# A change to a kernel

A Trainium2 kernel in raw Bass. Each change is traced through the code before it is run; then its result is given, and at the end why.

## The inputs

From the reference program:

~~~python
kernel_name = 'mk_xattn_ffn_d1_seqx_r8_b68cb5'
~~~

The reference program's inputs, by name, type and shape:

~~~text
x: float32 [8, 256, 128]
ctx_1024: float32 [8, 256, 128]
L0_xattn_W_Q: float32 [128, 128]
L0_xattn_W_K: float32 [128, 128]
L0_xattn_W_V: float32 [128, 128]
L0_xattn_W_O: float32 [128, 128]
L0_ffn_Wr: float32 [128, 8]
L0_ffn_br: float32 [8]
L0_ffn_W1: float32 [8, 128, 256]
L0_ffn_b1: float32 [8, 256]
L0_ffn_W2: float32 [8, 256, 128]
L0_ffn_b2: float32 [8, 128]
~~~

## The kernel

This version passes the check below. Parts that the changes do not touch are left out, as marked.

~~~python
from contextlib import ExitStack
import concourse.bass as bass
from concourse import mybir
F32 = mybir.dt.float32
F32R = mybir.dt.float32r
U32 = mybir.dt.uint32
ALU = mybir.AluOpType
ACT = mybir.ActivationFunctionType
AX = mybir.AxisListType
P = 128
EPS = 1e-5
def build(nc, x, ctx_t, w_attn, wr, br, w1, b1_t, w2, b2, out):
    B, S, D = x.shape
    H, DH = 8, D // 8
    E, HID = w1.shape[0], w1.shape[2]
    TT = S // P
    HC = HID // P
    PAIRS = H // 2
    UNITS = TT * TT
    HQ = H * P
    BANK = 512
    SCALE = float(DH) ** -0.5
    assert D == P and S == 256 and UNITS == 4
    with ExitStack() as stack:
        def sb(name, shape, dt=F32):
            return stack.enter_context(nc.sbuf_tensor(name, shape, dt))
        def ps(name, shape, dt=F32):
            return stack.enter_context(nc.psum_tensor(name, shape, dt))
        def sem(name):
            return stack.enter_context(nc.semaphore(name))
        ident = sb("ident", [P, P])
# ... lines 32 to 42 left out
        wr_parts = sb("wr_parts", [P, 2, E], F32R)
# ... lines 44 to 54 left out
        k_parts = sb("k_parts", [P, 2, S], F32R)
        k_stack = sb("k_stack", [P, PAIRS, S], F32R)
        q_stack = sb("q_stack", [P, PAIRS, 2, S], F32R)
        v_pad = sb("v_pad", [P, TT, H, 32])
        q_scratch = nc.dram_tensor("q_scratch", (P, 2, S), F32, kind="Internal").ap()
        k_scratch = nc.dram_tensor("k_scratch", (2, P, 2, S), F32, kind="Internal").ap()
        shift_m = sb("shift_m", [P, 2, P], F32R)
# ... lines 62 to 73 left out
        ln2_var = sb("ln2_var", [P, TT])
        ln2_rstd = sb("ln2_rstd", [P, TT])
        x1n = sb("x1n", [P, TT, D])
        x1T_hi = sb("x1T_hi", [P, S], F32R)
        x1T_lo = sb("x1T_lo", [P, S], F32R)
        logits_lo = sb("logits_lo", [P, TT, E])
        logits = sb("logits", [P, TT, E])
        top8 = sb("top8", [P, TT, 8])
# ... lines 82 to 88 left out
        chosen_exp = sb("chosen_exp", [P, TT, E])
        gate_sum = sb("gate_sum", [P, TT])
        gate_rcp = sb("gate_rcp", [P, TT])
        gates = sb("gates", [P, TT, E])
        gatesT = sb("gatesT", [E, S])
        hT = sb("hT", [P, 2, HC, S])
        acc = sb("acc", [P, TT, D])
# ... lines 96 to 99 left out
        misc_ps = ps("misc_ps", [P, BANK])
# ... lines 101 to 109 left out
        q_done, q_hi_made, q_lo_made, q_spilled = (
            sem("q_done"), sem("q_hi_made"), sem("q_lo_made"), sem("q_spilled"))
        k_done, k_hi_made, k_lo_made, k_spilled = (
            sem("k_done"), sem("k_hi_made"), sem("k_lo_made"), sem("k_spilled"))
        k_spilled2, k_stack_in, q_stack_in = sem("k_spilled2"), sem("k_stack_in"), sem("q_stack_in")
        v_done, v_taken = sem("v_done"), sem("v_taken")
# ... lines 116 to 120 left out
        av_done, heads_taken, wo_done, x1_made = (
            sem("av_done"), sem("heads_taken"), sem("wo_done"), sem("x1_made"))
        ln2_step, ln2_var_made, ln2_rstd_made, x1n_made = (
            sem("ln2_step"), sem("ln2_var_made"), sem("ln2_rstd_made"), sem("x1n_made"))
        x1T_done, x1T_hi_made, x1T_lo_made = sem("x1T_done"), sem("x1T_hi_made"), sem("x1T_lo_made")
        router_done, logits_made, router_step, rel_made, rel_exp_made, gates_made = (
            sem("router_done"), sem("logits_made"), sem("router_step"), sem("rel_made"),
            sem("rel_exp_made"), sem("gates_made"))
        gatesT_done, gatesT_taken, b2_done, b2_added = (
            sem("gatesT_done"), sem("gatesT_taken"), sem("b2_done"), sem("b2_added"))
        h_done, relu_made, y_done, gated, stored = (
            sem("h_done"), sem("relu_made"), sem("y_done"), sem("gated"), sem("stored"))
        ROUTER_STEPS = 9
        SUMS_BY_PE = UNITS - 1
        B2_AFTER = 1
        def wait(eng, semaphore, n):
            if not (isinstance(n, int) and n <= 0):
                eng.wait_ge(semaphore, n)
        def pipeline(eng, step):
            step(0, True, True, False, False)
            step(1, True, True, True, False)
            with eng.Fori(2, B - 1) as i:
                step(i, True, True, True, True)
            step(B - 1, True, False, True, True)
            step(B, False, False, True, True)
            step(B + 1, False, False, False, True)
        OLD = 3
        SLOTS = E
        def expert_up_at(slot, new, old):
            if slot < OLD:
                return (2, E - OLD + slot) if old else None
            return (1, slot - OLD) if new else None
# ... lines 153 to 156 left out
        def first_sum_ps(u):
            return (y_ps[:, 0, 0:P], y_ps[:, 1, 0:P], h_ps[:, 0:P])[u - 1]
        def two_banks(i):
            return isinstance(i, int) and i >= B
        def hidden(i, e):
            return score_ps[:, 0, 0:HC * S] if two_banks(i) and e % 2 else h_ps[:]
# ... lines 163 to 165 left out
            def load_tokens(b):
                wait(sp, xn_made, b)
                sp.dma_start(x_ln[:], x[b].rearrange("(t p) d -> p t d", p=P)).then_inc(x_ln_in, 16)
# ... lines 169 to 201 left out
            def step(i, attend, prepare, new, old):
                if prepare and new:
                    load_tokens(i + 1)
                    load_context(i + 1)
                if attend:
                    load_residual(i)
                if prepare and not new:
                    sp.dma_start(w1_sb[:], w1.rearrange("e d h -> d e h")).then_inc(w1_in, 16)
                if prepare:
                    spill_k(i + 1)
                    load_k_stack(i + 1)
                    spill_q(i + 1)
                    load_q_stack(i + 1)
                if prepare and not new:
                    sp.dma_start(w2_sb[:], w2.rearrange("e (c p) d -> p (e c) d", p=P)).then_inc(w2_in, 16)
                if old:
                    store(i - 2)
# ... lines 219 to 232 left out
            sp.wait_ge(stored, 16 * (B + 1))
        @block.tensor
        def _(pe):
            def transpose_tokens(b1, b2):
                if b1 is not None:
                    pe.wait_ge(xn_made, b1 + 1)
                    pe.wait_ge(k_hi_made, b1 + 1)
                    pe.wait_ge(k_lo_made, b1 + 1)
                if b2 is not None:
                    pe.wait_ge(x1n_made, b2 + 1)
                if b1 is not None:
                    for t in range(TT):
                        mm = nc.tensor.transpose(misc_ps[:, t * P:(t + 1) * P], xn[:, t, :], ident[:])
                    mm.then_inc(xnT_done, 1)
                if b2 is not None:
                    for t in range(TT):
                        mm = nc.tensor.transpose(misc_ps[:, S + t * P:S + (t + 1) * P], x1n[:, t, :], ident[:])
                    mm.then_inc(x1T_done, 1)
            def project_q(b):
                pe.wait_ge(xnT_taken, b + 1)
                nc.tensor.matmul(misc_ps[:, 0:S], w_qkvo[:, 0, :], xnT[:], start=True, stop=True).then_inc(q_done, 1)
            def project_k(b):
                pe.wait_ge(ctx_in, 16 * (b + 1))
                wait(pe, v_taken, b)
                wait(pe, heads_taken, b - 1)
                nc.tensor.matmul(misc_ps[:, S:2 * S], w_qkvo[:, 1, :], ctxT_in[:], start=True, stop=True).then_inc(k_done, 1)
            def project_v(b):
                for t in range(TT):
                    mm = nc.tensor.matmul(misc_ps[:, S + t * P:S + (t + 1) * P], ctxT_in[:, t * P:(t + 1) * P],
                                          w_qkvo[:, 2, :], start=True, stop=True)
                mm.then_inc(v_done, 1)
            def scores(b, u):
                n, kt, qt = UNITS * b + u, u // TT, u % TT
                if u == 0:
                    pe.wait_ge(k_stack_in, 32 * (b + 1))
                    pe.wait_ge(q_stack_in, 64 * (b + 1))
                wait(pe, exp_made, n - 1)
                for j in range(PAIRS):
                    mm = nc.tensor.matmul(
                        score_ps[:, u % 2, 2 * j * P:(2 * j + 2) * P], k_stack[:, j, kt * P:(kt + 1) * P],
                        q_stack[:, j, :, qt * P:(qt + 1) * P], start=(j % 2 == 0), stop=True,
                        skip_group_check=True)
                mm.then_inc(scores_done, 1)
            def subtract_max(b, u):
                pe.wait_ge(max_made, UNITS * b + u + 1)
                m4 = shift_m[:, u % 2, :].unsqueeze(1).to_broadcast([P, BANK // P, P])
                for half in range(2):
                    mm = nc.tensor.matmul(score_ps[:, u % 2, half * BANK:(half + 1) * BANK], neg_ident[:], m4,
                                          start=False, stop=True, skip_group_check=True)
                    if u == UNITS - 2 and half == 0:
                        mm.then_inc(stacks_free, 16)
                mm.then_inc(shifted, 1)
            def wait_for_b2_or_q(i, prepare, new):
                if new:
                    pe.wait_ge(b2_added, i)
                elif prepare:
                    pe.wait_ge(q_hi_made, i + 2)
                    pe.wait_ge(q_lo_made, i + 2)
            def attend_values(b):
                pe.wait_ge(attn0_made, b + 1)
                pe.wait_ge(attn_made, (UNITS - 1) * (b + 1))
                pe.wait_ge(v_taken, b + 1)
                for odd in range(2):
                    for kt in range(TT):
                        for g in range(PAIRS):
                            h = 2 * g + odd
                            mm = nc.tensor.matmul(misc_ps[32 * g:32 * g + 32, 0:S], v_pad[:, kt, h, :],
                                                  attn[:, kt, h, :], start=(odd == 0 and kt == 0),
                                                  stop=(odd == 1 and kt == TT - 1))
                mm.then_inc(av_done, 1)
            def project_out(b, attend):
                pe.wait_ge(heads_taken, b + 1)
                if attend:
                    pe.wait_ge(v_taken, b + 2)
                for t in range(TT):
                    mm = nc.tensor.matmul(misc_ps[:, t * P:(t + 1) * P], headsT[:, t * P:(t + 1) * P],
                                          w_qkvo[:, 3, :], start=True, stop=True)
                mm.then_inc(wo_done, 1)
            def route(b):
                if isinstance(b, int) and b == 0:
                    pe.wait_ge(wr_hi_made, 1)
                    pe.wait_ge(wr_lo_made, 1)
                for t in range(TT):
                    at = S + 2 * t * E
                    nc.tensor.matmul(misc_ps[:, at:at + 2 * E], x1T_hi[:, t * P:(t + 1) * P],
                                     wr_parts[:].rearrange("p k e -> p (k e)"), start=True, stop=True,
                                     skip_group_check=True)
                    mm = nc.tensor.matmul(misc_ps[:, at:at + E], x1T_lo[:, t * P:(t + 1) * P], wr_parts[:, 0, :],
                                          start=False, stop=True, skip_group_check=True)
                mm.then_inc(router_done, 1)
            def project_q_and_route(b1, b2):
                if b2 is not None:
                    pe.wait_ge(x1T_hi_made, b2 + 1)
                    pe.wait_ge(x1T_lo_made, b2 + 1)
                if b1 is not None:
                    project_q(b1)
                if b2 is not None:
                    route(b2)
            def transpose_gates(b, prepare):
                pe.wait_ge(gates_made, b + 1)
                if prepare:
                    pe.wait_ge(q_hi_made, b + 3)
                    pe.wait_ge(q_lo_made, b + 3)
                for t in range(TT):
                    mm = nc.tensor.transpose(misc_ps[0:E, t * P:(t + 1) * P], gates[:, t, :], ident[:])
                mm.then_inc(gatesT_done, 1)
            def gated_b2(b):
                pe.wait_ge(gatesT_taken, b + 1)
                for t in range(TT):
                    mm = nc.tensor.matmul(misc_ps[:, t * P:(t + 1) * P], gatesT[:, t * P:(t + 1) * P], b2_sb[:],
                                          start=True, stop=True)
                mm.then_inc(b2_done, 1)
            def expert_up(i, b, e):
                n = E * b + e
                if e == 0:
                    pe.wait_ge(x1T_hi_made, b + 1)
                    pe.wait_ge(x1T_lo_made, b + 1)
                if e == 0 and isinstance(b, int) and b == 0:
                    pe.wait_ge(w1_hi_made, 2)
# ... lines 352 to 355 left out
                else:
                    wait(pe, relu_made, n)
                for c in range(HC):
                    for k, (w, xt) in enumerate(((w1_lo, x1T_hi), (w1_hi, x1T_lo), (w1_hi, x1T_hi))):
                        mm = nc.tensor.matmul(hidden(i, e)[:, c * S:(c + 1) * S], w[:, e, c * P:(c + 1) * P], xt[:],
                                              start=(k == 0), stop=(k == 2))
                mm.then_inc(h_done, 1)
            def expert_down(b, e):
                n = E * b + e
                if e == 0 and isinstance(b, int) and b == 0:
                    pe.wait_ge(w2_in, 16)
                pe.wait_ge(relu_made, n + 1)
                wait(pe, gated, n - 1)
                for t in range(TT):
                    for c in range(HC):
                        mm = nc.tensor.matmul(y_ps[:, e % 2, t * D:(t + 1) * D], hT[:, e % 2, c, t * P:(t + 1) * P],
                                              w2_sb[:, e * HC + c, :], start=(c == 0), stop=(c == HC - 1))
                mm.then_inc(y_done, 1)
            def up(i, slot, new, old):
                if at := expert_up_at(slot, new, old):
                    expert_up(i, i - at[0], at[1])
            def down(i, slot, new, old):
                if at := expert_down_at(slot, new, old):
                    expert_down(i - at[0], at[1])
            def head_sum(b, u):
                n = UNITS * b + u
                pe.wait_ge(exp_made, n + 1)
                pe.wait_ge(sum_made, n)
                for h in range(H):
                    mm = nc.tensor.matmul(first_sum_ps(u), ident[:], e_sb[:, u, h * P:(h + 1) * P],
                                          start=(h == 0), stop=(h == H - 1))
                mm.then_inc(sum_made, 1)
            def first_step():
                project_k(1)
                subtract_max(0, 0)
                subtract_max(0, 1)
                transpose_tokens(1, None)
                scores(0, 2)
                project_q_and_route(1, None)
                scores(0, 3)
                subtract_max(0, 2)
                head_sum(0, 1)
                subtract_max(0, 3)
                head_sum(0, 2)
                wait_for_b2_or_q(0, True, False)
                project_v(1)
                head_sum(0, 3)
                attend_values(0)
                scores(1, 0)
                scores(1, 1)
            def step(i, attend, prepare, new, old):
                if prepare and not new:
                    first_step()
                    return
                f = i - 1 if new else None
                coming = i + 1 if prepare else None
                up(i, 0, new, old)
                if prepare:
                    project_k(i + 1)
                if new:
                    project_out(f, attend)
                if attend:
                    subtract_max(i, 0)
                down(i, 0, new, old)
                up(i, 1, new, old)
                if attend:
                    scores(i, 2)
                    subtract_max(i, 1)
                down(i, 1, new, old)
                up(i, 2, new, old)
                if attend:
                    scores(i, 3)
                transpose_tokens(coming, f)
                down(i, 2, new, old)
                if attend:
                    subtract_max(i, 2)
                project_q_and_route(coming, f)
                up(i, 3, new, old)
                if attend:
                    subtract_max(i, 3)
                down(i, 3, new, old)
                up(i, 4, new, old)
                down(i, 4, new, old)
                up(i, 5, new, old)
                if new:
                    transpose_gates(f, prepare)
                down(i, 5, new, old)
                up(i, 6, new, old)
                if new:
                    gated_b2(f)
                down(i, 6, new, old)
                up(i, 7, new, old)
                if prepare:
                    scores(i + 1, 0)
                wait_for_b2_or_q(i, prepare, new)
                if prepare:
                    project_v(i + 1)
                down(i, 7, new, old)
                if attend:
                    attend_values(i)
                if prepare:
                    scores(i + 1, 1)
            pe.wait_ge(ident_made, 1)
            pe.wait_ge(wq_in, 16)
            project_k(0)
            transpose_tokens(0, None)
            project_q(0)
            pe.wait_ge(q_hi_made, 1)
            pe.wait_ge(q_lo_made, 1)
            project_v(0)
            scores(0, 0)
            scores(0, 1)
            pe.wait_ge(neg_ident_made, 1)
# ... lines 469 to 471 left out
        def _(act):
            def take(dst, src, done, b, made):
                act.wait_ge(done, b + 1)
                nc.scalar.activation(dst, src, ACT.Copy).then_inc(made, 1)
# ... lines 476 to 480 left out
            def take_q_hi(b, new):
                if new:
                    act.wait_ge(router_done, b - 1)
                wait(act, q_spilled, 16 * b)
                take(q_parts[:, 0, :], misc_ps[:, 0:S], q_done, b, q_hi_made)
            def take_k_hi(b, new):
                if new:
                    act.wait_ge(x1_made, b - 1)
                wait(act, k_spilled, 16 * b)
                take(k_parts[:, 0, :], misc_ps[:, S:2 * S], k_done, b, k_hi_made)
            def take_v(b):
                wait(act, av_done, b)
                if isinstance(b, int) and b == 0:
                    act.wait_ge(v_zeroed, 1)
                dst = v_pad[:].rearrange("p k (j o) (a d) -> p (k j) (o a) d", o=2, d=DH)[:, :, 0:4:3, :]
                take(dst, misc_ps[:, S:2 * S].rearrange("p (n o d) -> p n o d", o=2, d=DH), v_done, b, v_taken)
            def exponentiate(b, u):
                n = UNITS * b + u
                act.wait_ge(shifted, n + 1)
                if u == 0:
                    wait(act, attn0_made, b)
                else:
                    wait(act, attn_made, (UNITS - 1) * (b - 1) + u)
                nc.scalar.activation(e_sb[:, u, :], score_ps[:, u % 2, :], ACT.Exp, scale=SCALE).then_inc(exp_made, 1)
            def invert_sum(b, u):
                n = UNITS * b + u
                act.wait_ge(sum_made, n + 1)
                src = first_sum_ps(u) if isinstance(b, int) and b == 0 and u > 0 else e_sum[:, u, :]
                nc.scalar.activation(log_sum[:, u, :], src, ACT.Ln).then_inc(log_made, 1)
                act.wait_ge(log_made, n + 1)
                nc.scalar.activation(e_rcp[:, u, :], log_sum[:, u, :], ACT.Exp, scale=-1.0).then_inc(rcp_made, 1)
            def take_heads(b):
                wait(act, wo_done, b)
                take(headsT[:], misc_ps[:, 0:S], av_done, b, heads_taken)
            def take_x1T_hi(b):
                wait(act, h_done, E * b)
                take(x1T_hi[:], misc_ps[:, S:2 * S], x1T_done, b, x1T_hi_made)
            def router_exp(b):
                act.wait_ge(rel_made, b + 1)
                nc.scalar.activation(rel_exp[:], rel[:], ACT.Exp).then_inc(rel_exp_made, 1)
            def take_gatesT(b):
                wait(act, b2_done, b)
                take(gatesT[:], misc_ps[0:E, 0:S], gatesT_done, b, gatesT_taken)
            def relu(i, b, e):
# ... lines 525 to 531 left out
            def relu_at(i, slot, new, old):
                if up := expert_up_at(slot, new, old):
                    relu(i, i - up[0], up[1])
            def first_step():
                take_k_hi(1, False)
                exponentiate(0, 0)
                exponentiate(0, 1)
                take_xnT(1, False)
                exponentiate(0, 2)
                take_q_hi(1, False)
                invert_sum(0, 0)
                exponentiate(0, 3)
                invert_sum(0, 1)
                invert_sum(0, 2)
                invert_sum(0, 3)
                split_w1()
                take_heads(0)
                take_v(1)
            def step(i, attend, prepare, new, old):
                if prepare and not new:
                    first_step()
                    return
                f = i - 1
                relu_at(i, 0, new, old)
                if attend:
                    exponentiate(i, 0)
                relu_at(i, 1, new, old)
                if prepare:
                    take_k_hi(i + 1, new)
                if attend:
                    exponentiate(i, 1)
                if prepare:
                    take_xnT(i + 1, new)
                if new:
                    take_x1T_hi(f)
                relu_at(i, 2, new, old)
                if attend:
                    exponentiate(i, 2)
                if prepare:
                    take_q_hi(i + 1, new)
                relu_at(i, 3, new, old)
                if attend:
                    exponentiate(i, 3)
                if new:
                    router_exp(f)
                relu_at(i, 4, new, old)
                if attend:
                    invert_sum(i, 0)
                    invert_sum(i, 1)
                relu_at(i, 5, new, old)
                if new:
                    take_gatesT(f)
                if attend:
                    invert_sum(i, 2)
                relu_at(i, 6, new, old)
                if attend:
                    invert_sum(i, 3)
                relu_at(i, 7, new, old)
                if prepare:
                    take_v(i + 1)
                if attend:
                    take_heads(i)
            def split_w1():
                act.wait_ge(w1_in, 16)
                for half in range(0, E, E // 2):
                    nc.scalar.activation(w1_hi[:, half:half + E // 2, :], w1_sb[:, half:half + E // 2, :],
                                         ACT.Copy).then_inc(w1_hi_made, 1)
# ... lines 599 to 606 left out
        def _(dve):
# ... lines 608 to 611 left out
            def norm_vars(b1, b2):
                if b1 is not None:
                    dve.wait_ge(ln1_step, 2 * b1 + 1)
                if b2 is not None:
                    dve.wait_ge(x1_made, b2 + 1)
                    norm_stats(x1, ln2_stats, ln2_step)
                if b1 is not None:
                    for t in range(TT):
                        op = nc.vector.bn_aggr(ln1_mv[:, t, :], ln1_stats[:, t, :])
                    op.then_inc(ln1_step, 1)
                    dve.wait_ge(ln1_step, 2 * b1 + 2)
                    if b2 is not None:
                        dve.wait_ge(ln2_step, 2 * b2 + 1)
                    nc.vector.tensor_scalar(ln1_var[:], ln1_mv[:, :, 1], EPS, None, ALU.add).then_inc(ln1_var_made, 1)
                if b2 is not None:
                    if b1 is None:
                        dve.wait_ge(ln2_step, 2 * b2 + 1)
                    for t in range(TT):
                        op = nc.vector.bn_aggr(ln2_mv[:, t, :], ln2_stats[:, t, :])
                    op.then_inc(ln2_step, 1)
                    dve.wait_ge(ln2_step, 2 * b2 + 2)
                    nc.vector.tensor_scalar(ln2_var[:], ln2_mv[:, :, 1], EPS, None, ALU.add).then_inc(ln2_var_made, 1)
# ... lines 634 to 636 left out
            def add_residual(b):
                dve.wait_ge(wo_done, b + 1)
                dve.wait_ge(x_res_in, 16 * (b + 1))
                wait(dve, gated, E * b - E + 1)
                nc.vector.tensor_tensor(x1[:].rearrange("p t d -> p (t d)"), misc_ps[:, 0:S],
                                        x_res[:].rearrange("p t d -> p (t d)"), ALU.add).then_inc(x1_made, 1)
            def ln2_end(b):
                dve.wait_ge(ln2_rstd_made, b + 1)
                wait(dve, x1T_done, b)
                for t in range(TT):
                    op = nc.vector.tensor_scalar(x1n[:, t, :], x1[:, t, :], ln2_mv[:, t, 0:1], ln2_rstd[:, t:t + 1],
                                                 ALU.subtract, ALU.mult)
                op.then_inc(x1n_made, 1)
            def low_part(dst, half, hi, hi_made, b, made):
                dve.wait_ge(hi_made, b + 1)
                nc.vector.tensor_tensor(dst, misc_ps[:, half * S:(half + 1) * S], hi.bitcast(F32), ALU.subtract).then_inc(made, 1)
            def q_lo(b):
                low_part(q_parts[:, 1, :], 0, q_parts[:, 0, :], q_hi_made, b, q_lo_made)
            def k_lo(b):
                low_part(k_parts[:, 1, :], 1, k_parts[:, 0, :], k_hi_made, b, k_lo_made)
            def x1T_low(b):
                wait(dve, h_done, E * b)
                low_part(x1T_lo[:], 1, x1T_hi[:], x1T_hi_made, b, x1T_lo_made)
            def head_max(b, u):
                dve.wait_ge(scores_done, UNITS * b + u + 1)
                nc.vector.tensor_reduce(shift_m[:, u % 2, :], score_ps[:, u % 2, :].rearrange("p (h q) -> p q h", h=H),
                                        AX.X, ALU.max).then_inc(max_made, 1)
            def normalize(b, u):
                kt, qt = u // TT, u % TT
                dve.wait_ge(rcp_made, UNITS * b + u + 1)
                if u == 1:
                    wait(dve, av_done, b)
                nc.vector.tensor_tensor(attn[:, kt, :, qt * P:(qt + 1) * P],
                                        e_sb[:, u, :].rearrange("p (h q) -> p h q", h=H),
                                        e_rcp[:, u, :].unsqueeze(1).to_broadcast([P, H, P]),
                                        ALU.mult).then_inc(attn_made, 1)
            def take_logits(b, prepare):
                dve.wait_ge(router_done, b + 1)
                if prepare:
                    dve.wait_ge(q_hi_made, b + 3)
                parts = misc_ps[:, S:S + 2 * TT * E].rearrange("p (t k e) -> p t k e", k=2, e=E)
                nc.vector.tensor_tensor(logits_lo[:], parts[:, :, 1, :], br_sb[:].unsqueeze(1).to_broadcast([P, TT, E]),
                                        ALU.add).then_inc(logits_lo_made, 1)
                dve.wait_ge(logits_lo_made, b + 1)
                nc.vector.tensor_tensor(logits[:], parts[:, :, 0, :], logits_lo[:], ALU.add).then_inc(logits_made, 1)
            def choose_experts(b):
                at = ROUTER_STEPS * b
                for t in range(TT):
                    op = nc.vector.max(top8[:, t, :], logits[:, t, :])
                op.then_inc(router_step, 1)
                dve.wait_ge(router_step, at + 1)
                nc.vector.tensor_tensor(rel[:], logits[:], top8[:, :, 0:1].to_broadcast([P, TT, E]),
                                        ALU.subtract).then_inc(rel_made, 1)
                for t in range(TT):
                    op = nc.vector.max_index(top8_at[:, t, :], top8[:, t, :], logits[:, t, :])
                op.then_inc(router_step, 1)
                dve.wait_ge(router_step, at + 2)
                nc.vector.tensor_copy(top8_at_f[:], top8_at[:]).then_inc(router_step, 1)
                dve.wait_ge(router_step, at + 3)
                for n, place in enumerate((first, second)):
                    nc.vector.tensor_tensor(place[:], iota8[:].unsqueeze(1).to_broadcast([P, TT, E]),
                                            top8_at_f[:, :, n:n + 1].to_broadcast([P, TT, E]),
                                            ALU.is_equal).then_inc(router_step, 1)
                dve.wait_ge(router_step, at + 5)
                nc.vector.tensor_tensor(chosen[:], first[:], second[:], ALU.add).then_inc(router_step, 1)
            def make_gates(b):
                at = ROUTER_STEPS * b
                dve.wait_ge(rel_exp_made, b + 1)
                dve.wait_ge(router_step, at + 6)
                nc.vector.tensor_tensor(chosen_exp[:], rel_exp[:], chosen[:], ALU.mult).then_inc(router_step, 1)
                dve.wait_ge(router_step, at + 7)
                nc.vector.tensor_reduce(gate_sum[:], chosen_exp[:], AX.X, ALU.add).then_inc(router_step, 1)
                dve.wait_ge(router_step, at + 8)
                nc.vector.reciprocal(gate_rcp[:], gate_sum[:]).then_inc(router_step, 1)
                dve.wait_ge(router_step, at + 9)
                nc.vector.tensor_tensor(gates[:], chosen_exp[:], gate_rcp[:].unsqueeze(2).to_broadcast([P, TT, E]),
                                        ALU.mult).then_inc(gates_made, 1)
            def add_expert(b, e):
                n = E * b + e
                dve.wait_ge(y_done, n + 1)
                wait(dve, gated, n)
                if e == 0:
                    dve.wait_ge(gates_made, b + 1)
                if e == B2_AFTER + 1:
                    dve.wait_ge(b2_added, b + 1)
                if e == E - 1:
                    dve.wait_ge(stored, 16 * (b + 1))
                src = x1 if e == 0 else acc
                dst = y_out if e == E - 1 else acc
                for t in range(TT):
                    op = nc.vector.scalar_tensor_tensor(out=dst[:, t, :], in0=y_ps[:, e % 2, t * D:(t + 1) * D],
                                                        scalar=gates[:, t, e:e + 1], in1=src[:, t, :],
                                                        op0=ALU.mult, op1=ALU.add)
                op.then_inc(gated, 1)
            def add_b2(b):
                dve.wait_ge(b2_done, b + 1)
                dve.wait_ge(gated, E * b + B2_AFTER + 1)
                nc.vector.tensor_tensor(acc[:].rearrange("p t d -> p (t d)"), misc_ps[:, 0:S],
                                        acc[:].rearrange("p t d -> p (t d)"), ALU.add).then_inc(b2_added, 1)
            def step(i, attend, prepare, new, old):
                if prepare and not new:
                    first_step()
                    return
                f, g = i - 1, i - 2
                if attend:
                    head_max(i, 1)
                if prepare:
                    ln1_begin(i + 1)
                if new:
                    add_residual(f)
                norm_vars(i + 1 if prepare else None, f if new else None)
                if old:
                    add_expert(g, 4)
                if prepare:
                    k_lo(i + 1)
                if new:
                    ln2_end(f)
                if attend:
                    head_max(i, 2)
                if old:
                    add_expert(g, 5)
                if new:
                    x1T_low(f)
                if attend:
                    head_max(i, 3)
                if old:
                    add_expert(g, 6)
                if new:
                    take_logits(f, prepare)
                    dve.wait_ge(logits_made, f + 1)
                if prepare:
                    q_lo(i + 1)
                if new:
                    choose_experts(f)
                if old:
                    add_expert(g, 7)
                if new:
                    make_gates(f)
                    add_expert(f, 0)
                if attend:
                    normalize(i, 1)
                if new:
                    add_expert(f, 1)
                if attend:
                    normalize(i, 2)
                if new:
                    add_b2(f)
                if attend:
                    normalize(i, 3)
                if new:
                    add_expert(f, 2)
                    add_expert(f, 3)
                if prepare:
                    head_max(i + 1, 0)
            def first_step():
                head_max(0, 1)
                k_lo(1)
                head_max(0, 2)
                head_max(0, 3)
                q_lo(1)
                normalize(0, 1)
                normalize(0, 2)
                normalize(0, 3)
                head_max(1, 0)
# ... lines 801 to 833 left out
            def ln1_rstd_of(b):
                rstd(b, ln1_var, ln1_var_made, ln1_rstd, ln1_rstd_made)
# ... lines 836 to 841 left out
            def head_sum(b, u):
                n = UNITS * b + u
                at = 0 if isinstance(n, int) and n == 0 else 2 * (n - SUMS_BY_PE)
                pool.wait_ge(exp_made, n + 1)
                e = e_sb[:, u, :]
                nc.gpsimd.tensor_tensor(half_sum[:], e[:, 0:HQ // 2], e[:, HQ // 2:HQ], ALU.add).then_inc(sum_step, 1)
                pool.wait_ge(sum_step, at + 1)
                nc.gpsimd.tensor_tensor(quarter_sum[:], half_sum[:, 0:HQ // 4], half_sum[:, HQ // 4:HQ // 2],
                                        ALU.add).then_inc(sum_step, 1)
                pool.wait_ge(sum_step, at + 2)
                if isinstance(n, int) and n == UNITS:
                    pool.wait_ge(sum_made, n)
                nc.gpsimd.tensor_tensor(e_sum[:, u, :], quarter_sum[:, 0:P], quarter_sum[:, P:2 * P],
                                        ALU.add).then_inc(sum_made, 1)
            def normalize(b, u, made):
                kt, qt = u // TT, u % TT
                pool.wait_ge(rcp_made, UNITS * b + u + 1)
                wait(pool, av_done, b)
                nc.gpsimd.tensor_tensor(attn[:, kt, :, qt * P:(qt + 1) * P],
                                        e_sb[:, u, :].rearrange("p (h q) -> p h q", h=H),
                                        e_rcp[:, u, :].unsqueeze(1).to_broadcast([P, H, P]),
                                        ALU.mult).then_inc(made, 1)
            def step(i, attend, prepare, new, old):
                if prepare and not new:
                    first_step()
                    return
                f = i - 1
                if prepare:
                    centre(i + 1)
                if new:
                    rstd(f, ln2_var, ln2_var_made, ln2_rstd, ln2_rstd_made)
                if prepare:
                    ln1_rstd_of(i + 1)
                    ln1_end(i + 1)
                if attend:
                    head_sum(i, 0)
                    head_sum(i, 1)
                    head_sum(i, 2)
                    head_sum(i, 3)
                    normalize(i, 0, attn0_made)
            def first_step():
                head_sum(0, 0)
                normalize(0, 0, attn0_made)
                for half in range(2):
                    pool.wait_ge(w1_hi_made, half + 1)
                    part = slice(half * E // 2, (half + 1) * E // 2)
                    nc.gpsimd.tensor_tensor(w1_lo[:, part, :], w1_sb[:, part, :], w1_hi[:, part, :].bitcast(F32),
                                            ALU.subtract).then_inc(w1_lo_made, 1)
# ... lines 890 to 902 left out
def kernel(x, ctx_1024, L0_xattn_W_Q, L0_xattn_W_K, L0_xattn_W_V, L0_xattn_W_O, L0_ffn_Wr, L0_ffn_br,
# ... lines 904 to 907 left out
    E, HID = L0_ffn_b1.shape
# ... lines 909 to 922 left out
    for name, a in given.items():
        a = np.ascontiguousarray(a)
        arrays[f"in_{name}"] = a
        args.append(nc.dram_tensor(f"in_{name}", a.shape, mybir.dt.from_np(a.dtype), kind="ExternalInput").ap())
    shape = tuple(np.asarray(x).shape)
    args.append(nc.dram_tensor("out_y", shape, F32, kind="ExternalOutput").ap())
# ... lines 929 to 932 left out
~~~

## The check

Each version is built for the chip and then run in the instruction-level simulator with its race detector on. The run must end, and the outputs must be finite and agree with the reference within bounds. A version can fail by a data race, a semaphore race, a deadlock, NaN or inf, wrong values, a read of memory that it has not written, or a refusal by the build. The simulator fills memory that was never written with NaN and refuses most reads of bytes that still belong to an earlier tile.

## Change 1, to the kernel above

~~~diff
--- before.py
+++ after.py
@@ -55,7 +55,7 @@
         k_parts = sb("k_parts", [P, 2, S], F32R)
         k_stack = sb("k_stack", [P, PAIRS, S], F32R)
         q_stack = sb("q_stack", [P, PAIRS, 2, S], F32R)
-        v_pad = sb("v_pad", [P, TT, H, 32])
+        v_pad = sb("v_pad", [P, 2, TT, H, 32])
         q_scratch = nc.dram_tensor("q_scratch", (P, 2, S), F32, kind="Internal").ap()
         k_scratch = nc.dram_tensor("k_scratch", (2, P, 2, S), F32, kind="Internal").ap()
         shift_m = sb("shift_m", [P, 2, P], F32R)
@@ -74,8 +74,8 @@
         ln2_var = sb("ln2_var", [P, TT])
         ln2_rstd = sb("ln2_rstd", [P, TT])
         x1n = sb("x1n", [P, TT, D])
-        x1T_hi = sb("x1T_hi", [P, S], F32R)
-        x1T_lo = sb("x1T_lo", [P, S], F32R)
+        x1T_hi = sb("x1T_hi", [P, 2, S], F32R)
+        x1T_lo = sb("x1T_lo", [P, 2, S], F32R)
         logits_lo = sb("logits_lo", [P, TT, E])
         logits = sb("logits", [P, TT, E])
         top8 = sb("top8", [P, TT, 8])
@@ -89,7 +89,7 @@
         chosen_exp = sb("chosen_exp", [P, TT, E])
         gate_sum = sb("gate_sum", [P, TT])
         gate_rcp = sb("gate_rcp", [P, TT])
-        gates = sb("gates", [P, TT, E])
+        gates = sb("gates", [P, 2, TT, E])
         gatesT = sb("gatesT", [E, S])
         hT = sb("hT", [P, 2, HC, S])
         acc = sb("acc", [P, TT, D])
@@ -132,19 +132,19 @@
             sem("h_done"), sem("relu_made"), sem("y_done"), sem("gated"), sem("stored"))
         ROUTER_STEPS = 9
         SUMS_BY_PE = UNITS - 1
-        B2_AFTER = 1
+        B2_AFTER = 2
         def wait(eng, semaphore, n):
             if not (isinstance(n, int) and n <= 0):
                 eng.wait_ge(semaphore, n)
         def pipeline(eng, step):
             step(0, True, True, False, False)
             step(1, True, True, True, False)
-            with eng.Fori(2, B - 1) as i:
+            for i in range(2, B - 1):
                 step(i, True, True, True, True)
             step(B - 1, True, False, True, True)
             step(B, False, False, True, True)
             step(B + 1, False, False, False, True)
-        OLD = 3
+        OLD = 5
         SLOTS = E
         def expert_up_at(slot, new, old):
             if slot < OLD:
@@ -233,7 +233,9 @@
             sp.wait_ge(stored, 16 * (B + 1))
         @block.tensor
         def _(pe):
-            def transpose_tokens(b1, b2):
+            def transpose_tokens(b1, b2, b3):
+                if b3 is not None:
+                    pe.wait_ge(b2_added, b3 + 1)
                 if b1 is not None:
                     pe.wait_ge(xn_made, b1 + 1)
                     pe.wait_ge(k_hi_made, b1 + 1)
@@ -256,7 +258,11 @@
                 wait(pe, v_taken, b)
                 wait(pe, heads_taken, b - 1)
                 nc.tensor.matmul(misc_ps[:, S:2 * S], w_qkvo[:, 1, :], ctxT_in[:], start=True, stop=True).then_inc(k_done, 1)
-            def project_v(b):
+            def project_v(b, routed):
+                pe.wait_ge(q_hi_made, b + 1)
+                pe.wait_ge(q_lo_made, b + 1)
+                if routed is not None:
+                    pe.wait_ge(logits_made, routed + 1)
                 for t in range(TT):
                     mm = nc.tensor.matmul(misc_ps[:, S + t * P:S + (t + 1) * P], ctxT_in[:, t * P:(t + 1) * P],
                                           w_qkvo[:, 2, :], start=True, stop=True)
@@ -282,21 +288,16 @@
                     if u == UNITS - 2 and half == 0:
                         mm.then_inc(stacks_free, 16)
                 mm.then_inc(shifted, 1)
-            def wait_for_b2_or_q(i, prepare, new):
-                if new:
-                    pe.wait_ge(b2_added, i)
-                elif prepare:
-                    pe.wait_ge(q_hi_made, i + 2)
-                    pe.wait_ge(q_lo_made, i + 2)
             def attend_values(b):
+                wait(pe, gatesT_taken, b)
                 pe.wait_ge(attn0_made, b + 1)
                 pe.wait_ge(attn_made, (UNITS - 1) * (b + 1))
-                pe.wait_ge(v_taken, b + 1)
+                pe.wait_ge(v_taken, min(b + 2, B))
                 for odd in range(2):
                     for kt in range(TT):
                         for g in range(PAIRS):
                             h = 2 * g + odd
-                            mm = nc.tensor.matmul(misc_ps[32 * g:32 * g + 32, 0:S], v_pad[:, kt, h, :],
+                            mm = nc.tensor.matmul(misc_ps[32 * g:32 * g + 32, 0:S], v_pad[:, b % 2, kt, h, :],
                                                   attn[:, kt, h, :], start=(odd == 0 and kt == 0),
                                                   stop=(odd == 1 and kt == TT - 1))
                 mm.then_inc(av_done, 1)
@@ -314,10 +315,10 @@
                     pe.wait_ge(wr_lo_made, 1)
                 for t in range(TT):
                     at = S + 2 * t * E
-                    nc.tensor.matmul(misc_ps[:, at:at + 2 * E], x1T_hi[:, t * P:(t + 1) * P],
+                    nc.tensor.matmul(misc_ps[:, at:at + 2 * E], x1T_hi[:, b % 2, t * P:(t + 1) * P],
                                      wr_parts[:].rearrange("p k e -> p (k e)"), start=True, stop=True,
                                      skip_group_check=True)
-                    mm = nc.tensor.matmul(misc_ps[:, at:at + E], x1T_lo[:, t * P:(t + 1) * P], wr_parts[:, 0, :],
+                    mm = nc.tensor.matmul(misc_ps[:, at:at + E], x1T_lo[:, b % 2, t * P:(t + 1) * P], wr_parts[:, 0, :],
                                           start=False, stop=True, skip_group_check=True)
                 mm.then_inc(router_done, 1)
             def project_q_and_route(b1, b2):
@@ -331,13 +332,17 @@
             def transpose_gates(b, prepare):
                 pe.wait_ge(gates_made, b + 1)
                 if prepare:
-                    pe.wait_ge(q_hi_made, b + 3)
-                    pe.wait_ge(q_lo_made, b + 3)
-                for t in range(TT):
-                    mm = nc.tensor.transpose(misc_ps[0:E, t * P:(t + 1) * P], gates[:, t, :], ident[:])
+                    pe.wait_ge(v_taken, b + 3)
+                for t in range(TT):
+                    mm = nc.tensor.transpose(misc_ps[0:E, t * P:(t + 1) * P], gates[:, b % 2, t, :], ident[:])
                 mm.then_inc(gatesT_done, 1)
-            def gated_b2(b):
+            def gated_b2(b, prepare, new):
                 pe.wait_ge(gatesT_taken, b + 1)
+                if new:
+                    pe.wait_ge(x1_made, b + 2)
+                if prepare:
+                    pe.wait_ge(k_hi_made, b + 4)
+                    pe.wait_ge(k_lo_made, b + 4)
                 for t in range(TT):
                     mm = nc.tensor.matmul(misc_ps[:, t * P:(t + 1) * P], gatesT[:, t * P:(t + 1) * P], b2_sb[:],
                                           start=True, stop=True)
@@ -357,7 +362,7 @@
                     wait(pe, relu_made, n)
                 for c in range(HC):
                     for k, (w, xt) in enumerate(((w1_lo, x1T_hi), (w1_hi, x1T_lo), (w1_hi, x1T_hi))):
-                        mm = nc.tensor.matmul(hidden(i, e)[:, c * S:(c + 1) * S], w[:, e, c * P:(c + 1) * P], xt[:],
+                        mm = nc.tensor.matmul(hidden(i, e)[:, c * S:(c + 1) * S], w[:, e, c * P:(c + 1) * P], xt[:, b % 2, :],
                                               start=(k == 0), stop=(k == 2))
                 mm.then_inc(h_done, 1)
             def expert_down(b, e):
@@ -389,7 +394,7 @@
                 project_k(1)
                 subtract_max(0, 0)
                 subtract_max(0, 1)
-                transpose_tokens(1, None)
+                transpose_tokens(1, None, None)
                 scores(0, 2)
                 project_q_and_route(1, None)
                 scores(0, 3)
@@ -397,8 +402,7 @@
                 head_sum(0, 1)
                 subtract_max(0, 3)
                 head_sum(0, 2)
-                wait_for_b2_or_q(0, True, False)
-                project_v(1)
+                project_v(1, None)
                 head_sum(0, 3)
                 attend_values(0)
                 scores(1, 0)
@@ -408,6 +412,7 @@
                     first_step()
                     return
                 f = i - 1 if new else None
+                g = i - 2 if old else None
                 coming = i + 1 if prepare else None
                 up(i, 0, new, old)
                 if prepare:
@@ -421,11 +426,13 @@
                 if attend:
                     scores(i, 2)
                     subtract_max(i, 1)
+                if old:
+                    gated_b2(g, prepare, new)
                 down(i, 1, new, old)
                 up(i, 2, new, old)
                 if attend:
                     scores(i, 3)
-                transpose_tokens(coming, f)
+                transpose_tokens(coming, f, g)
                 down(i, 2, new, old)
                 if attend:
                     subtract_max(i, 2)
@@ -437,19 +444,16 @@
                 up(i, 4, new, old)
                 down(i, 4, new, old)
                 up(i, 5, new, old)
-                if new:
-                    transpose_gates(f, prepare)
+                if prepare:
+                    project_v(i + 1, f)
                 down(i, 5, new, old)
                 up(i, 6, new, old)
-                if new:
-                    gated_b2(f)
                 down(i, 6, new, old)
                 up(i, 7, new, old)
                 if prepare:
                     scores(i + 1, 0)
-                wait_for_b2_or_q(i, prepare, new)
-                if prepare:
-                    project_v(i + 1)
+                if new:
+                    transpose_gates(f, prepare)
                 down(i, 7, new, old)
                 if attend:
                     attend_values(i)
@@ -458,11 +462,9 @@
             pe.wait_ge(ident_made, 1)
             pe.wait_ge(wq_in, 16)
             project_k(0)
-            transpose_tokens(0, None)
+            transpose_tokens(0, None, None)
             project_q(0)
-            pe.wait_ge(q_hi_made, 1)
-            pe.wait_ge(q_lo_made, 1)
-            project_v(0)
+            project_v(0, None)
             scores(0, 0)
             scores(0, 1)
             pe.wait_ge(neg_ident_made, 1)
@@ -489,10 +491,10 @@
                 wait(act, k_spilled, 16 * b)
                 take(k_parts[:, 0, :], misc_ps[:, S:2 * S], k_done, b, k_hi_made)
             def take_v(b):
-                wait(act, av_done, b)
-                if isinstance(b, int) and b == 0:
+                wait(act, av_done, b - 1)
+                if b == 0:
                     act.wait_ge(v_zeroed, 1)
-                dst = v_pad[:].rearrange("p k (j o) (a d) -> p (k j) (o a) d", o=2, d=DH)[:, :, 0:4:3, :]
+                dst = v_pad[:, b % 2].rearrange("p k (j o) (a d) -> p (k j) (o a) d", o=2, d=DH)[:, :, 0:4:3, :]
                 take(dst, misc_ps[:, S:2 * S].rearrange("p (n o d) -> p n o d", o=2, d=DH), v_done, b, v_taken)
             def exponentiate(b, u):
                 n = UNITS * b + u
@@ -513,8 +515,8 @@
                 wait(act, wo_done, b)
                 take(headsT[:], misc_ps[:, 0:S], av_done, b, heads_taken)
             def take_x1T_hi(b):
-                wait(act, h_done, E * b)
-                take(x1T_hi[:], misc_ps[:, S:2 * S], x1T_done, b, x1T_hi_made)
+                wait(act, h_done, E * (b - 1))
+                take(x1T_hi[:, b % 2, :], misc_ps[:, S:2 * S], x1T_done, b, x1T_hi_made)
             def router_exp(b):
                 act.wait_ge(rel_made, b + 1)
                 nc.scalar.activation(rel_exp[:], rel[:], ACT.Exp).then_inc(rel_exp_made, 1)
@@ -545,8 +547,8 @@
                 invert_sum(0, 2)
                 invert_sum(0, 3)
                 split_w1()
+                take_v(1)
                 take_heads(0)
-                take_v(1)
             def step(i, attend, prepare, new, old):
                 if prepare and not new:
                     first_step()
@@ -579,16 +581,16 @@
                     invert_sum(i, 0)
                     invert_sum(i, 1)
                 relu_at(i, 5, new, old)
-                if new:
-                    take_gatesT(f)
+                if prepare:
+                    take_v(i + 1)
                 if attend:
                     invert_sum(i, 2)
                 relu_at(i, 6, new, old)
                 if attend:
                     invert_sum(i, 3)
                 relu_at(i, 7, new, old)
-                if prepare:
-                    take_v(i + 1)
+                if new:
+                    take_gatesT(f)
                 if attend:
                     take_heads(i)
             def split_w1():
@@ -655,8 +657,8 @@
             def k_lo(b):
                 low_part(k_parts[:, 1, :], 1, k_parts[:, 0, :], k_hi_made, b, k_lo_made)
             def x1T_low(b):
-                wait(dve, h_done, E * b)
-                low_part(x1T_lo[:], 1, x1T_hi[:], x1T_hi_made, b, x1T_lo_made)
+                wait(dve, h_done, E * (b - 1))
+                low_part(x1T_lo[:, b % 2, :], 1, x1T_hi[:, b % 2, :], x1T_hi_made, b, x1T_lo_made)
             def head_max(b, u):
                 dve.wait_ge(scores_done, UNITS * b + u + 1)
                 nc.vector.tensor_reduce(shift_m[:, u % 2, :], score_ps[:, u % 2, :].rearrange("p (h q) -> p q h", h=H),
@@ -709,7 +711,7 @@
                 dve.wait_ge(router_step, at + 8)
                 nc.vector.reciprocal(gate_rcp[:], gate_sum[:]).then_inc(router_step, 1)
                 dve.wait_ge(router_step, at + 9)
-                nc.vector.tensor_tensor(gates[:], chosen_exp[:], gate_rcp[:].unsqueeze(2).to_broadcast([P, TT, E]),
+                nc.vector.tensor_tensor(gates[:, b % 2], chosen_exp[:], gate_rcp[:].unsqueeze(2).to_broadcast([P, TT, E]),
                                         ALU.mult).then_inc(gates_made, 1)
             def add_expert(b, e):
                 n = E * b + e
@@ -725,7 +727,7 @@
                 dst = y_out if e == E - 1 else acc
                 for t in range(TT):
                     op = nc.vector.scalar_tensor_tensor(out=dst[:, t, :], in0=y_ps[:, e % 2, t * D:(t + 1) * D],
-                                                        scalar=gates[:, t, e:e + 1], in1=src[:, t, :],
+                                                        scalar=gates[:, b % 2, t, e:e + 1], in1=src[:, t, :],
                                                         op0=ALU.mult, op1=ALU.add)
                 op.then_inc(gated, 1)
             def add_b2(b):
@@ -746,48 +748,50 @@
                     add_residual(f)
                 norm_vars(i + 1 if prepare else None, f if new else None)
                 if old:
-                    add_expert(g, 4)
+                    add_expert(g, 2)
                 if prepare:
                     k_lo(i + 1)
+                if old:
+                    add_b2(g)
                 if new:
                     ln2_end(f)
                 if attend:
                     head_max(i, 2)
                 if old:
-                    add_expert(g, 5)
+                    add_expert(g, 3)
                 if new:
                     x1T_low(f)
                 if attend:
                     head_max(i, 3)
                 if old:
-                    add_expert(g, 6)
+                    add_expert(g, 4)
                 if new:
                     take_logits(f, prepare)
                     dve.wait_ge(logits_made, f + 1)
                 if prepare:
                     q_lo(i + 1)
+                if old:
+                    add_expert(g, 5)
                 if new:
                     choose_experts(f)
                 if old:
+                    add_expert(g, 6)
+                if new:
+                    make_gates(f)
+                if attend:
+                    normalize(i, 1)
+                if old:
                     add_expert(g, 7)
-                if new:
-                    make_gates(f)
+                if attend:
+                    normalize(i, 2)
+                if new:
                     add_expert(f, 0)
                 if attend:
-                    normalize(i, 1)
+                    normalize(i, 3)
+                if prepare:
+                    head_max(i + 1, 0)
                 if new:
                     add_expert(f, 1)
-                if attend:
-                    normalize(i, 2)
-                if new:
-                    add_b2(f)
-                if attend:
-                    normalize(i, 3)
-                if new:
-                    add_expert(f, 2)
-                    add_expert(f, 3)
-                if prepare:
-                    head_max(i + 1, 0)
             def first_step():
                 head_max(0, 1)
                 k_lo(1)
~~~

### Trace

**Step 1. The hunks, in order.**
- `v_pad` becomes `[P, 2, TT, H, 32]`. `x1T_hi` and `x1T_lo` become `[P, 2, S]`. `gates` becomes `[P, 2, TT, E]`.
- `B2_AFTER` goes from 1 to 2, `Fori` becomes a Python `for`, and `OLD` goes from 3 to 5.
- `transpose_tokens` gains a `b2_added` wait. `project_v` gains q and `logits_made` waits. `wait_for_b2_or_q` is gone.
- `attend_values` waits on `gatesT_taken` and on `v_taken` at `min(b + 2, B)`.
- `transpose_gates` waits on `v_taken`. `gated_b2` gains x1 and k waits and moves one step later.
- PE order: `project_v` follows slot 5's up, `transpose_gates` follows `scores(i + 1, 0)`, and `gated_b2` follows `subtract_max(i, 1)`.
- ACT: `take_v` moves earlier, `take_gatesT` later. The waits in `take_v` and `take_x1T_hi` loosen by one batch.
- DVE: `x1T_low` loosens, and expert adds become g 2..7, then f 0..1.

Left out: `expert_down_at`, `relu`, part of `expert_up`, `take_xnT`, the loads and stores, and the zeroing of `v_pad`. Nothing is assumed against them.

**Step 2. Space and shapes.** Per partition the growth is 2048 (`v_pad`) + 2 × 1024 (x1T) + 64 (`gates`) = 4160 bytes. The full total cannot be formed. PSUM is unchanged. The slice `v_pad[:, b % 2]` has the old four dimensions, so `take_v`'s rearrange holds. `w` and `xt[:, b % 2, :]` stay `[P, P]` and `[P, S]`. Dimension 0 remains the partition everywhere.

**Step 3. Integers instead of a register.** Does an `isinstance(b, int) and b == 0` branch now fire a second time? Batch 0's expert 0 runs in step 1, already an integer step. Pool's `n == UNITS` is step 1, and `first_sum_ps` is selected only for step 0. `two_banks` needs `i >= B`. `b % 2` and `min(b + 2, B)` see integers. No branch changes sides.

**Step 4. Expert slots.** Up slots 0..4 carry g's experts 3..7, and slots 5..7 carry f's 0..2. DVE adds g 2..7 and f 0..1, which fits downs one expert behind ups; the old pairing (up 5 of g at slot 0, adds from 4) had the same lag. At i = B the first old expert is 3, odd as 5 was, so it again goes to `score_ps`. Its last exponentiation precedes `attend_values(B - 1)`, which PE has already waited through.

**Step 5. x1T.** Batch b is read in steps b+1 and b+2. `take_x1T_hi(b)` and `x1T_low(b)` wait for `h_done` at `E * (b - 1)`, so batch b-2, the half's former owner, has finished. For b = 2 the wait is 8: batch 0 is done. Its routing matmuls are earlier on PE, and the Trainium skill's tensor engine page says matmuls complete in program order.

**Step 6. v_pad.** `take_v(i + 1)` waits for `av_done` at i, meaning batches 0..i-1 were consumed; its half was last read by batch i-1. `attend_values(i)` reads the other half. Every write of batch i precedes through `v_taken`.

**Step 7. misc_ps, one bank, steady step i.** The Trainium skill's PSUM page says engines collide by bank and quadrant, so disjoint halves do not help. The chain is as follows.
- `project_k(i+1)` waits `v_taken` i+1 and `heads_taken` i.
- `project_out(i-1)` follows. `take_k_hi(i+1)` waits `x1_made` i, so it reads after the residual; `k_lo` reads after it.
- `gated_b2(i-2)` waits `x1_made` at i and k hi and lo at i+2. All readers are finished. `add_b2` then reads.
- `transpose_tokens(i+1, i-1, i-2)` waits `b2_added` i-1: that read is closed.
- `project_q` and `route` wait for `xnT_taken` and x1T hi and lo. `take_q_hi` waits `router_done` i, then `take_logits` waits `q_hi_made` i+2, then `q_lo`.
- `project_v(i+1, f)` waits q hi and lo at i+2 and `logits_made` at i. `take_v` is the sole reader.
- `transpose_gates(f)` waits `v_taken` f+3 = i+2.
- `attend_values(i)` waits `gatesT_taken` i, which includes f, and `take_heads(i)` gates the next `project_k`.

Each removed wait of `wait_for_b2_or_q` has a successor in this chain.

**Step 8. First and last steps.** Step 0: `project_v(1, None)` waits q at 2; `attend_values(0)` waits `v_taken` 2, and ACT now runs `take_v(1)` before `take_heads(0)`, as needed. Step 1: with no `gated_b2`, what protects the residual's read from `transpose_tokens`? Its `k_hi_made` 3 follows `take_k_hi(2, True)`, which waits `x1_made` 1. Step B-1: `gated_b2(B-3, False, True)` waits `x1_made` B-1; `attend_values` waits `v_taken` B, a reachable value. Step B: the same with `x1_made` B. Step B+1: `gated_b2(B-1)` waits `gatesT_taken` B, taken in step B.

**Step 9. Gates, gatesT, acc.** `make_gates(f)` fills one half while `add_expert(g, 7)` still reads the other. The half's earlier readers are batch f-2: its adds were awaited through `gated`, and its transpose precedes `b2_done`, which `add_b2` awaited. `take_gatesT(f)` waits `b2_done` f, so the previous matmul has read `gatesT`. `add_b2(g)` waits `gated` 8g+3, and expert 3 waits `b2_added`, so `acc` keeps its order. `add_expert(f, 0)` comes after `add_expert(g, 7)` and waits for it.

**Step 10. Cycles of waits.** `gated_b2` precedes slot 1's down. It needs `k_lo`, which DVE issues after `add_expert(g, 2)`, needing only slot 0's down; ACT's `take_k_hi` needs relu at slots 0 and 1. Progress. `project_v` needs `q_lo`, behind `add_expert(g, 4)` (slot 2's down). `take_v` sits between inversions 1 and 2 and needs up slots through 5, whose relus precede it. `make_gates` needs `add_expert(g, 6)` (slot 4) and `router_exp`, which precedes relu 4 on ACT. `normalize(i, 3)` follows `add_expert(f, 0)`, needing slot 6's down, ahead of `attend_values` on PE. `head_max(i+1, 0)` needs `scores(i+1, 0)`, issued before `transpose_gates`; `shift_m[:, 0]` was last read by the earlier `subtract_max(i, 2)`. No cycle appears.

**Step 11. Forecast.** No fault was found. The riskiest access is `gated_b2` writing `misc_ps` in the following step; the `x1_made`, `k_hi_made` and `k_lo_made` waits close it, and `pe.wait_ge(b2_added, b3 + 1)` protects its reader. What remains is the unseen code, chiefly `expert_down_at`. The version is expected to pass.

Verdict before the run: it passes the check (chance of passing: 85 in 100).

### Result

The version passed the check. It also gave the right result on a Trainium2 chip.

## Why change 1 passed

A near version failed with a data race:

~~~text
PsumBankConflict: PSUM bank conflict (core 0): PE WRITE(misc_ps) and the earlier Activation READ(misc_ps) both use PSUM bank 7, partitions 0-31, and nothing orders them: the earlier instruction is Activation instruction #22 and engine PE is only synchronized with Activation instructions through #19.
Prior Instruction I-1940 : ACT Activation wait:S[v_done]>=2 out=[dt.float32@v_pad_set+512:[[1024, 128], [64, 8], [48, 2], [1, 16]]] in=[dt.float32@misc_ps_set+256:[[512, 128], [1, 256]], 0, 1, 0] func=ActivationFunctionType.Copy  update:S[v_taken]++1
[cut]
~~~

From that version to this one:

~~~diff
--- before.py
+++ after.py
@@ -293,5 +293,5 @@
                 pe.wait_ge(attn0_made, b + 1)
                 pe.wait_ge(attn_made, (UNITS - 1) * (b + 1))
-                pe.wait_ge(v_taken, b + 1)
+                pe.wait_ge(v_taken, min(b + 2, B))
                 for odd in range(2):
                     for kt in range(TT):
~~~

The easiest place to break is step 0. `project_v(1, None)` fills `misc_ps[:, S:2 * S]`, and `attend_values(0)` then writes columns `0:S` of the same bank. Before the change, `take_v(1)` waited for `av_done` 1 and followed `take_heads(0)` on ACT, so it could not read until `attend_values(0)` had finished. The change loosens that to `wait(act, av_done, b - 1)` and moves `take_v(1)` ahead of `take_heads(0)`.

The order now comes from `pe.wait_ge(v_taken, min(b + 2, B))`, which is 2 for batch 0. With `b + 1` the value is 1, already met by `take_v(0)`.

The message names this pair: the Activation copy with `wait:S[v_done]>=2` is `take_v(1)`. Its output at `v_pad_set+512` is the second half (2 × 8 × 32 = 512 elements), and PE's write hits partitions 0-31 of bank 7. `attend_values(0)` with g = 0 is likely that write.

From step 1 to step B-2, `pe.wait_ge(v_taken, b + 3)` in `transpose_gates` gives the same order; step 0 runs no `transpose_gates`. The deciding rule, that engines must be kept apart by bank and quadrant even on disjoint columns, comes from the Trainium skill's PSUM page and agrees with the message.

The trace in hindsight. The forecast was right. Step 8 decided it: "`attend_values(0)` waits `v_taken` 2, and ACT now runs `take_v(1)` before `take_heads(0)`" is the pair on which the near version raced. Step 7 gives the bank rule and the steady-state chain. Step 11 ranked `gated_b2` as riskiest; its waits do hold, while the near version's run shows the fault in `attend_values`. Steps 4 and 10 rest partly on the left-out `expert_down_at` and `relu`, and step 2 could not form the space total. The pass settles those doubts for this version: it built, ended with right values, and was also right on the chip.

To carry over. When a PSUM reader moves ahead of another engine's write to the same bank and its own wait is loosened, check that the writer now waits for that reader's count. Do so in the first trip too, where a conditional step that otherwise gives the order is skipped.
